# A change to a kernel

A Trainium2 kernel in Tile for eight cores. Each change is traced through the code before it is run; then its result is given, and at the end why.

## The inputs

From the reference program:

~~~python
kernel_name = 'mk_conv_attn_hybrid_d2_conv_nhwc256_r2_eed214'
~~~

The reference program's inputs, by name, type and shape, before any split over the cores:

~~~text
x: bfloat16 [4, 48, 48, 128]
L0_conv_sin: bfloat16 [48, 48, 16]
L0_conv_cos: bfloat16 [48, 48, 16]
L0_conv_mask: bfloat16 [8, 2304, 2304]
L0_conv_Wq: bfloat16 [128, 128]
L0_conv_bq: bfloat16 [128]
L0_conv_Wk: bfloat16 [128, 128]
L0_conv_bk: bfloat16 [128]
L0_conv_Wv: bfloat16 [128, 128]
L0_conv_bv: bfloat16 [128]
L0_conv_dw_w: bfloat16 [5, 5, 1, 128]
L0_conv_dw_b: bfloat16 [128]
L0_conv_Wo: bfloat16 [128, 128]
L0_conv_bo: bfloat16 [128]
L1_attn_Wq: bfloat16 [128, 128]
L1_attn_bq: bfloat16 [128]
L1_attn_Wk: bfloat16 [128, 128]
L1_attn_bk: bfloat16 [128]
L1_attn_Wv: bfloat16 [128, 128]
L1_attn_bv: bfloat16 [128]
L1_ffn_Wr: bfloat16 [128, 8]
L1_ffn_br: bfloat16 [8]
L1_ffn_W1: bfloat16 [8, 128, 256]
L1_ffn_b1: bfloat16 [8, 256]
L1_ffn_W2: bfloat16 [8, 256, 128]
L1_ffn_b2: bfloat16 [8, 128]
L1_ffn_gamma: bfloat16 [128]
L1_ffn_beta: bfloat16 [128]
~~~

## The kernel

This version passes the check below. Parts that the changes do not touch are left out, as marked.

~~~python
import concourse.bass as bass
import concourse.tile as tile
from concourse import mybir
from concourse.masks import make_identity
DT = mybir.dt
BF = DT.bfloat16
F32 = DT.float32
AF = mybir.ActivationFunctionType
ALU = mybir.AluOpType
AX = mybir.AxisListType
GROUPS = [list(range(8))]
NT = 2304
HS = 31
RT = 62
NTL = 38
# ... lines 16 to 22 stand in the diff
        "L0_conv_mask": (ax, None, None),
        "L0_conv_Wq": (None, ax),
        "L0_conv_Wk": (None, ax),
        "L0_conv_bq": (ax,),
        "L0_conv_bk": (ax,),
        "L0_conv_Wv": (None, ax),
        "L0_conv_bv": (ax,),
        "L0_conv_dw_w": (None, None, None, ax),
        "L0_conv_dw_b": (ax,),
    }
def kernel(tc, ins, outs):
    nc = tc.nc
    pid = nc.partition_id()
    half = pid % 2
    bo = pid // 2
    x = ins["x"]
    xf = x[:, :, :, :].rearrange("b h w c -> (b h w) c")
    outf = outs[0][:, :, :, :].rearrange("b h w c -> (b h w) c")
    const = tc.sbuf_pool(name="const", bufs=1)
    cp = const.__enter__()
    dram = tc.tile_pool(name="dram", bufs=1, space=bass.MemoryType.DRAM)
    dp = dram.__enter__()
    def cct(shape, dtype, name):
        return cp.tile(shape, dtype, name=name)
    ident = cct([128, 128], BF, "ident")
    make_identity(nc, ident[:])
    identf = cct([128, 128], F32, "identf")
    nc.gpsimd.tensor_copy(identf[:], ident[:])
    ones = cct([128, 128], BF, "ones")
    nc.gpsimd.memset(ones[:], 1.0)
    onesf = cct([128, 128], F32, "onesf")
    nc.gpsimd.memset(onesf[:], 1.0)
    eps5 = cct([128, 1], F32, "eps5")
    nc.gpsimd.memset(eps5[:], 1e-5)
    id4 = cct([128, 4, 128], BF, "id4")
    nc.gpsimd.tensor_copy(id4[:], ident[:].unsqueeze(1).to_broadcast([128, 4, 128]))
    mhalf = cct([128, 18], F32, "mhalf")
    nc.gpsimd.memset(mhalf[:], -0.5)
    Osb = cct([128, NPAD], BF, "osb")
# ... lines 62 to 69 stand in the diff
    xoO = cct([128, 9, 128], BF, "xoO")
    LPoO = cct([128, 9, 128], BF, "LPoO")
    wo = cct([128, 128], BF, "wo")
    bor = cct([1, 3, 128], BF, "bor")
    bvr = cct([1, 3, 128], BF, "bvr")
    wqk = cct([128, 3, 128], BF, "wqk")
    brw = cct([1, 4, 128], BF, "brw")
    wT = cct([128, 2, 128], BF, "wT")
    wTd = cct([128, 128], F32, "wTd")
    wT0 = cct([128, 1], F32, "wT0")
    gneg = cct([128, 1], F32, "gneg")
    G = cct([128, 128], BF, "G")
    bqf = cct([128, 1], F32, "bqf")
    gcol = cct([128, 1], F32, "gcol")
    vgb = cct([128, 3, 128], F32, "vgb")
    W1 = cct([128, 8, 256], BF, "W1")
    W2 = cct([128, 8, 2, 128], BF, "W2")
    b1r = cct([16, 128], BF, "b1r")
    b1 = cct([128, 8, 2], F32, "b1")
    b2r = cct([1, 8, 128], BF, "b2r")
    wrb = cct([128, 8], BF, "wrb")
    wr = cct([128, 8], F32, "wr")
    brb = cct([1, 8], BF, "brb")
    br = cct([1, 8], F32, "br")
# ... lines 94 to 100 stand in the diff
    Q = [lc.tile([128, 2, 2, 32], BF, name=f"q{j}") for j in range(NQ)]
    VA = lc.tile([128, 18, 4, 32], BF, name="va")
    C = lc.tile([128, NT], BF, name="c")
    QXN = (15, NTL - 15)
    QX1 = [lc.tile([128, 2, RT * n], BF, name=f"qx{j}") for j, n in enumerate(QXN)]
    dm = lc.tile([128, 2, 32], BF, name="dm")
    mask = ins["L0_conv_mask"]
    def load_kp(t):
        for h in range(2):
            m0 = t * RT + HS * h
            r = min(HS, NT - m0)
            if r > 0:
                nc.sync.dma_start(out=KP[t % NKP][64 * h + 33:64 * h + 33 + r], in_=mask[0, m0:m0 + r, :].unsqueeze(1).to_broadcast([r, 2, NT]))
    pro = tc.sbuf_pool(name="pro", bufs=1)
    pp = pro.__enter__()
    with tc.sbuf_pool(name="pro2", bufs=2) as pp2, tc.psum_pool(name="props", bufs=1) as ps:
        xt = [pp2.tile([128, 18, 128], BF, name=f"xt{b}", bufs=1) for b in range(4)]
        sc2 = pp2.tile([128, 2, 18, 16], BF, name="sc2", bufs=1)
        wsm = pp.tile([128, 2, 16], BF, name="wsm")
        brow = pp.tile([1, 4, 16], BF, name="brow")
        wvh = pp.tile([128, 16], BF, name="wvh")
        dww = pp.tile([25, 16], BF, name="dww")
        def load_x(b, eng):
            eng.dma_start(out=xt[b][:], in_=xf[b * NT:(b + 1) * NT, :].rearrange("(p i) c -> p i c", i=18))
        load_x(0, nc.sync)
        load_x(1, nc.scalar)
        load_x(2, nc.sync)
        for k, nm in enumerate(("L0_conv_cos", "L0_conv_sin")):
            nc.sync.dma_start(out=sc2[:, k], in_=ins[nm][:, :, :].rearrange("h w d -> (h w) d").rearrange("(p i) d -> p i d", i=18))
        load_x(3, nc.scalar)
        nc.scalar.dma_start(out=wsm[:, 0, :], in_=ins["L0_conv_Wq"][:, :])
        nc.scalar.dma_start(out=wsm[:, 1, :], in_=ins["L0_conv_Wk"][:, :])
        for k, nm in enumerate(("L0_conv_bq", "L0_conv_bk", "L0_conv_bv", "L0_conv_dw_b")):
            nc.sync.dma_start(out=brow[:, k, :], in_=ins[nm][:].unsqueeze(0))
        nc.scalar.dma_start(out=wvh[:], in_=ins["L0_conv_Wv"][:, :])
        nc.scalar.dma_start(out=dww[:], in_=ins["L0_conv_dw_w"][:, :, :, :].rearrange("a b o c -> (a b o) c"))
        WB = pp.tile([128, 2, 2, 2, 2, 16], BF, name="WB")
        fl = pp.tile([128, 2, 512], BF, name="fl")
        nc.vector.memset(fl[:, 0], -1.0)
        nc.vector.memset(fl[:, 1], 1.0)
        nc.vector.memset(WB[:], 0.0)
        nc.vector.tensor_copy(KP[0][:].rearrange("p a (b n) -> p (a b) n", n=256),
                              fl[:, 0:1, 0:256].to_broadcast([128, 18, 256]))
        for j in range(2):
            nc.vector.tensor_copy(QX1[j][:].rearrange("p a (b n) -> p (a b) n", n=RT), fl[:, 1:2, 0:RT].to_broadcast([128, 2 * QXN[j], RT]))
        for h in range(2):
            nc.vector.memset(QX1[1][64 * h:64 * h + 32, :, NT - HS - RT * QXN[0]:], 0.0)
        gm = pp.tile([128, 128], F32, name="gm")
        nc.gpsimd.memset(gm[:], 0.25)
        gmv = gm[:].rearrange("p (g f) -> p g f", f=4)
        nc.gpsimd.affine_select(out=gmv, in_=gmv, compare_op=ALU.is_ge, fill=0.0, base=0,
                                pattern=[[-4, 32], [0, 4]], channel_multiplier=1)
        nc.gpsimd.affine_select(out=gmv, in_=gmv, compare_op=ALU.is_ge, fill=0.0, base=3,
                                pattern=[[4, 32], [0, 4]], channel_multiplier=-1)
        nc.gpsimd.memset(VA[:], 0.0)
        nc.gpsimd.memset(VA[:, :, :, 16:17], 1.0)
        WVP = pp.tile([128, 4, 2, 4, 16], BF, name="WVP")
        nc.gpsimd.memset(WVP[:], 0.0)
        VP = pp.tile([128, 53, 52], BF, name="VP")
        nc.gpsimd.memset(VP[:], 0.0)
        for b in range(4):
            nc.gpsimd.tensor_copy(WVP[:, b, :, b, :], wvh[:].unsqueeze(1).to_broadcast([128, 2, 16]))
        dw8 = pp.tile([25, 8, 16], BF, name="dw8")
        nc.gpsimd.tensor_copy(dw8[:], dww[:].unsqueeze(1).to_broadcast([25, 8, 16]))
        wr4 = pp.tile([128, 2, 2, 16], BF, name="wr4")
        BR = pp.tile([1, 4, 8, 16], BF, name="BR")
        br4 = pp.tile([1, 2, 2, 16], BF, name="br4")
        def rot4(dst, src, eng):
            for s, f in ((0, 1.0), (1, 0.25)):
                eng.tensor_scalar_mul(dst[:, 0, s, :], src[:, s, :], f)
                d2 = dst[:, 1, s, :].rearrange("p (i two) -> p i two", two=2)
                s2 = src[:, s, :].rearrange("p (i two) -> p i two", two=2)
                eng.tensor_scalar_mul(d2[:, :, 0], s2[:, :, 1], -f)
                eng.tensor_scalar_mul(d2[:, :, 1], s2[:, :, 0], f)
        mv = pp.tile([128, 4, 2], F32, name="mv")
        xT = [pp.tile([128, 128, 18], BF, name=f"xT{b}") for b in range(4)]
        xn = [xT[b][:].rearrange("c p i -> c (p i)") for b in range(4)]
        CS = [pp2.tile([128, 128, 18], BF, name=f"CS{k}", bufs=1) for k in range(2)]
        def batch_in(b):
            st = pp2.tile([128, 6, 6], F32, name="st")
            for g in range(3):
                tp = ps.tile([128, 6, 128], BF, name="tp", tag="tp", bufs=4)
                for i in range(6):
                    nc.tensor.transpose(tp[:, i, :], xt[b][:, g * 6 + i, :], ident[:])
                for s in range(2):
                    nc.vector.bn_stats(st[:, g * 2 + s, :], tp[:, s * 3:(s + 1) * 3, :].rearrange("c i p -> c (i p)"))
                nc.scalar.copy(xT[b][:, :, g * 6:(g + 1) * 6], tp[:].rearrange("c i p -> c p i"))
            nc.vector.bn_aggr(mv[:, b, :], st[:].rearrange("p a b -> p (a b)"))
        def tables(k):
            sc8 = pp2.tile([128, 18, 8, 16], BF, name="sc8", bufs=1)
            nc.vector.tensor_copy(sc8[:], sc2[:, k].unsqueeze(2).to_broadcast([128, 18, 8, 16]))
            for g in range(3):
                tp = ps.tile([128, 6, 128], BF, name="tp", tag="tp", bufs=4)
# ... lines 194 to 249 stand in the diff
                    for j in js:
                        nc.sync.dma_start(out=KP[j][64 * h:64 * h + 32, p, a:b], in_=C[64 + 32 * p:96 + 32 * p, a:b])
        def spread_q(j):
            a = RT * QXN[0] * j
# ... lines 254 to 260 stand in the diff
            ab = []
            for r in range(2):
                pj = ps.tile([128, 512], F32, name=f"pj{r}", tag=f"pj{r}")
                for e in range(2):
                    for s in range(2):
# ... lines 266 to 273 stand in the diff
                spread_q(0)
# ... lines 275 to 281 stand in the diff
        dwT = pp.tile([128, 3, 5], F32, name="dwT")
        wpv = wps[:, 0:25].rearrange("p (a b) -> p a b", b=5)
        nc.gpsimd.memset(dwT[:, 2, :], 0.0)
        for j in range(3):
            nc.vector.tensor_copy(dwT[0:64, j, :], wpv[0:64, 2 * j])
            if j < 2:
                nc.vector.tensor_copy(dwT[64:128, j, :], wpv[64:128, 2 * j + 1])
        DG = pp.tile([128, 3, 5, 64], BF, name="DG")
        id2 = pp.tile([128, 64], BF, name="id2")
        nc.gpsimd.tensor_copy(id2[0:64], ident[0:64, 0:64])
        nc.gpsimd.tensor_copy(id2[64:128], ident[64:128, 64:128])
        for j in range(3):
            for kx in range(5):
                nc.scalar.mul(DG[:, j, kx, :], id2[:], dwT[:, j, kx:kx + 1])
        LPs = pp.tile([128, 1152], BF, name="LPs")
    def load_weights():
        nc.gpsimd.dma_start(out=wo[:], in_=ins["L0_conv_Wo"][:, :])
        nc.gpsimd.dma_start(out=bor[:], in_=ins["L0_conv_bo"][:].unsqueeze(0).unsqueeze(0).to_broadcast([1, 3, 128]))
        nc.gpsimd.dma_start(out=bvr[:], in_=ins["L1_attn_bv"][:].unsqueeze(0).unsqueeze(0).to_broadcast([1, 3, 128]))
        for k, nm in enumerate(("L1_attn_Wq", "L1_attn_Wk", "L1_attn_Wv")):
            nc.gpsimd.dma_start(out=wqk[:, k, :], in_=ins[nm][:, :])
        for k, nm in enumerate(("L1_attn_bq", "L1_attn_bv", "L1_ffn_gamma", "L1_ffn_beta")):
            nc.gpsimd.dma_start(out=brw[:, k, :], in_=ins[nm][:].unsqueeze(0))
# ... lines 305 to 307 left out
        nc.gpsimd.dma_start(out=b2r[:], in_=ins["L1_ffn_b2"][:, :].unsqueeze(0))
        nc.gpsimd.dma_start(out=wrb[:], in_=ins["L1_ffn_Wr"][:, :])
        nc.gpsimd.dma_start(out=brb[:], in_=ins["L1_ffn_br"][:].unsqueeze(0))
        nc.gpsimd.dma_start(out=xo[:], in_=xf[bass.ds(bo * NT, NT), :].rearrange("(i p) c -> p i c", p=128))
        nc.gpsimd.dma_start(out=xoO[:], in_=xf[bass.ds(pid * 1152, 1152), :].rearrange("(p i) c -> p i c", i=9))
    def vproj_tok(pool, b):
        pv = pool.tile([128, 18, 16], F32, name="pvv", tag="aux")
        for i in range(18):
            nc.tensor.matmul(pv[:, i, :], lhsT=xn[b][:, i * 128:(i + 1) * 128], rhs=wvh[:], start=True, stop=True)
        nc.scalar.copy(VA[:, :, b, 0:16], pv[:])
    def lepe_items(pool):
        out = []
        for c in range(6):
            def vproj(c=c):
                pj = pool.tile([128, 8, 48], F32, name="lv", tag="aux")
                for b in range(4):
                    nc.tensor.matmul(pj[:].rearrange("p a b -> p (a b)"), lhsT=WVP[:, b].rearrange("p a b d -> p (a b d)"),
                                     rhs=xn[b][:, c * 384:(c + 1) * 384], start=b == 0, stop=b == 3)
                nc.scalar.activation(VP[0:64, 2 + c * 8:10 + c * 8, 2:50], pj[0:64], AF.Identity, bias=bcol[0:64, 2:3])
                nc.scalar.activation(VP[64:128, 1 + c * 8:9 + c * 8, 2:50], pj[64:128], AF.Identity, bias=bcol[64:128, 2:3])
            out.append(vproj)
        for q in range(12):
            def conv(q=q):
                pj = pool.tile([128, 2, 48], F32, name="lc", tag="aux")
                for k in range(15):
                    j, kx = divmod(k, 5)
                    for c in range(2):
                        y0 = 24 * c + 2 * q + 2 * j
                        nc.tensor.matmul(pj[64 * c:64 * c + 64], lhsT=DG[:, j, kx, :], rhs=VP[:, y0:y0 + 2, kx:kx + 48], start=k == 0, stop=k == 14)
                nc.scalar.activation(LPs[:, q * 96:(q + 1) * 96], pj[:].rearrange("p a b -> p (a b)"), AF.Identity, bias=bcol[:, 4:5])
            out.append(conv)
        def send():
            for c in range(2):
                for b in range(4):
                    nc.sync.dma_start(out=sendP[2 * b:2 * b + 2, :, c * 1152:(c + 1) * 1152].rearrange("s d n -> d s n"),
                                      in_=LPs[64 * c + 16 * b:64 * c + 16 * b + 16, :].unsqueeze(1).to_broadcast([16, 2, 1152]))
# ... lines 344 to 348 left out
        def p_wt():
            tp = pool.tile([128, 2, 128], BF, name="tpw", tag="aux")
            for k in range(2):
                nc.tensor.transpose(tp[:, k, :], wqk[:, k, :], ident[:])
# ... lines 353 to 358 left out
        def p_g():
            gp = pool.tile([128, 132], F32, name="gp", tag="aux")
            nc.tensor.matmul(gp[:, 0:128], lhsT=wT[:, 0, :], rhs=wT[:, 1, :], start=True, stop=True)
            nc.tensor.matmul(gp[:, 128:129], lhsT=brw[:, 0, :], rhs=ones[0:1, 0:1], start=True, stop=True)
            nc.scalar.mul(gneg[:], gp[:, 0:1], -1.0)
            nc.scalar.activation(G[:], gp[:, 0:128], AF.Identity, bias=gneg[:])
            nc.scalar.copy(bqf[:], gp[:, 128:129])
        def p_b():
            bp = pool.tile([128, 4, 128], F32, name="bp", tag="aux")
            nc.tensor.matmul(bp[:, 3, 0:1], lhsT=wTd[:], rhs=bqf[:], start=True, stop=True)
            for k in range(3):
                nc.tensor.matmul(bp[:, k, :], lhsT=ones[0:1, :], rhs=brw[:, k + 1, :], start=True, stop=True)
            nc.scalar.copy(vgb[:], bp[:, 0:3])
            nc.scalar.copy(gcol[:], bp[:, 3, 0:1])
        def p_b1():
            bp = pool.tile([128, 16], BF, name="b1p", tag="aux")
            nc.tensor.transpose(bp[:], b1r[:], ident[0:16, 0:16])
            nc.scalar.copy(b1[:].rearrange("p a b -> p (a b)"), bp[:])
        out += [p_wt, p_g, p_b, p_b1]
        return out
# ... lines 379 to 396 stand in the diff
            k += cc.remote_dma_broadcast_einops(LTp[j][:], sendL[j][:], remote_sem=recv, rearrange="R S n -> S R n")
            cc.wait_inc(recv, k, acquire=[OTp[j][:], LTp[j][:]])
    with tc.sbuf_pool(name="pt", bufs=2) as ptp, tc.sbuf_pool(name="mxp", bufs=4) as mp, \
            tc.psum_pool(name="s1", bufs=2) as s1p, tc.psum_pool(name="stp", bufs=3) as stp, \
            tc.psum_pool(name="auxp", bufs=1) as auxp:
        MX, MR, P_, PV_ = {}, {}, {}, {}
        def nset(t):
            return 2 if t * RT + HS < NT else 1
        def build_q(t):
            qj = 0 if t < QXN[0] else 1
            o = (t - QXN[0] * qj) * RT
            nc.gpsimd.tensor_mul(Q[t % NQ][:], QX1[qj][:, :, o:o + 32].unsqueeze(2).to_broadcast([128, 2, 2, 32]),
                                 dm[:].unsqueeze(1).to_broadcast([128, 2, 2, 32]))
        def s1_item(t, c):
            w = 512 if c < 4 else 256
            ns = nset(t)
# ... lines 413 to 415 left out
            for h in range(ns):
                for p in range(2):
                    nc.tensor.matmul(a[64 * p:64 * p + 64, h, 0:w], lhsT=Q[t % NQ][64 * h:64 * h + 64, p].rearrange("k b n -> k (b n)"),
                                     rhs=KP[t % NKP][64 * h:64 * h + 64, p, c * 512:c * 512 + w], start=True, stop=True)
            nc.vector.reduce_max(MX[t][:, 0:ns, c], a[:, 0:ns, 0:w], axis=AX.X)
            if c == 4:
                MR[t] = mp.tile([128, 2], BF, name="m2")
                nc.vector.reduce_max(MR[t][:, 0:ns], MX[t][:, 0:ns], axis=AX.X)
        def tr_item(t):
            ns = nset(t)
            tr = auxp.tile([2, 4, 128], F32, name="tr", tag="aux")
# ... lines 427 to 431 left out
        def st_item(t, k):
# ... lines 433 to 437 left out
            for j in range(nm):
                i = 4 * k + j
                for p in range(2):
                    for h in range(ns):
                        nc.tensor.matmul(aa[h][:, j, 2 * p:2 * p + 2], lhsT=KP[t % NKP][64 * h:64 * h + 64, p, i * 128:(i + 1) * 128],
                                         rhs=Q[t % NQ][64 * h:64 * h + 64, p], start=True, stop=True)
            for h in range(ns):
                nc.scalar.activation(P_[t][:, h, 4 * k:4 * k + nm], aa[h][:, 0:nm], AF.Exp)
            if k == 4 and t + NKP < NTL:
                load_kp(t + NKP)
        def pv_item(t, part):
            ns = nset(t)
            if part == 0:
                PV_[t] = auxp.tile([128, 2, 32], F32, name="pv", tag="aux")
            pv = PV_[t]
            for i in range(9 * part, 9 * part + 9):
                for b in range(4):
                    nc.tensor.matmul(pv[32 * b:32 * b + 32, 0:ns], lhsT=VA[:, i, b, :], rhs=P_[t][:, 0:ns, i, b, :], start=i == 0, stop=i == 17)
            if part == 1:
                nc.scalar.copy(Osb[:, t * RT:t * RT + HS * ns].rearrange("p (s n) -> p s n", s=ns), pv[:, 0:ns, 0:HS])
                if t in PIECE_AT:
                    exchange(PIECE_AT[t])
        PIECE_AT = {-(-n1 // RT) - 1: j for j, (n0, n1) in enumerate(PIECES)}
        LAG = 2
# ... lines 462 to 464 left out
        lep = lepe_items(auxp)
        with tc.manual_schedule(engines={mybir.EngineType.PE}):
            for t in range(NTL + LAG + 1):
                if t == 0:
                    nc.scalar.copy(KP[2][:], KP[0][:])
                    load_kp(2)
                if t == 1:
                    nc.gpsimd.tensor_copy(KP[3][:], KP[0][:])
                    load_kp(3)
                    spread_q(1)
                if t == 3:
                    load_weights()
                if t + AHEAD < NTL:
                    build_q(t + AHEAD)
                for c in range(5):
                    if t < NTL:
# ... lines 481 to 494 stand in the diff
    lp_ = late.__enter__()
    def ct(shape, dtype, name):
        return lp_.tile(shape, dtype, name=name)
    tnT = ct([128, NT], BF, "tnT")
    VB = ct([128, 18, 130], BF, "VB")
    QP = ct([128, 1152], BF, "QP")
    T2o = ct([128, 9, 128], F32, "T2o")
    negrow = ct([1, 512], BF, "negrow")
    nc.gpsimd.memset(negrow[:], -1.0)
    nc.gpsimd.memset(VB[:, :, 128:129], 1.0)
    def ln_rows(pool, src, i0, n, mvv, rr, nm, name, root=False):
        for i in range(i0, i0 + n):
            stt = pool.tile([128, 6], F32, name=name + "st", tag=name + "st", bufs=4)
            nc.vector.bn_stats(stt[:], src(i))
            nc.vector.bn_aggr(mvv[:, i, :], stt[:])
        sl = slice(i0, i0 + n)
        if root:
            nc.scalar.activation(rr[:, sl], mvv[:, sl, 1], AF.Sqrt, bias=eps5[:])
            nc.vector.reciprocal(rr[:, sl], rr[:, sl])
        else:
            nc.vector.tensor_scalar_add(rr[:, sl], mvv[:, sl, 1], 1e-5)
            nc.gpsimd.tensor_tensor(rr[:, sl], rr[:, sl], mhalf[:, sl], ALU.pow)
        if nm is None:
            return
        nc.vector.scalar_tensor_tensor(nm[:, sl], mvv[:, sl, 0], -1.0, rr[:, sl], ALU.mult, ALU.mult)
    AT = ct([128, NT], BF, "AT")
    ATo = ct([128, 9, 128], BF, "ATo")
    with tc.sbuf_pool(name="p2", bufs=1) as pp, tc.psum_pool(name="p2t", bufs=5) as tps, tc.psum_pool(name="p2m", bufs=3) as mmp:
        tn = pp.tile([128, 18, 128], BF, name="tn")
        R1 = pp.tile([8, 128], BF, name="R1")
        mvv = pp.tile([128, 18, 2], F32, name="mvv")
        rr = pp.tile([128, 18], F32, name="rr")
        nm = pp.tile([128, 18], F32, name="nm")
        tt = {}
        def prefill(g):
            tt[g] = tps.tile([128, 3, 128], F32, name="tt")
            nc.tensor.matmul(tt[g][:].rearrange("p a b -> p (a b)"), lhsT=ident[:], rhs=xo[:, g * 3:g * 3 + 3, :].rearrange("p a b -> p (a b)"), start=True, stop=False, skip_group_check=True)
            nc.tensor.matmul(tt[g][:].rearrange("p a b -> p (a b)"), lhsT=ones[0:1, :], rhs=bor[:].rearrange("o a b -> o (a b)"), start=False, stop=False, skip_group_check=True)
# ... lines 533 to 549 stand in the diff
            for k in range(k0, k0 + nk):
                nc.tensor.matmul(tile_of(k), lhsT=AT[:, k * 128:(k + 1) * 128], rhs=wo[:], start=False, stop=True, skip_group_check=True)
        def stB(j, k0, nk):
            ln_rows(pp, tile_of, k0, nk, mvv, rr, nm, "l1", root=True)
        def stC(j, k0, nk):
            for k in range(k0, k0 + nk):
                if k % 3 == 1:
                    nc.vector.tensor_scalar(tn[:, k, :], tile_of(k), rr[:, k:k + 1], nm[:, k:k + 1], ALU.mult, ALU.add)
                else:
                    nc.scalar.activation(tn[:, k, :], tile_of(k), AF.Identity, bias=nm[:, k:k + 1], scale=rr[:, k:k + 1])
            tp = mmp.tile([128, 3, 128], BF, name="tp2", tag="mm")
            for i in range(nk):
                nc.tensor.transpose(tp[:, i, :], tn[:, k0 + i, :], ident[:])
            nc.scalar.copy(tnT[:, k0 * 128:(k0 + nk) * 128], tp[:, 0:nk].rearrange("p a b -> p (a b)"))
        def stD(j, k0, nk):
            vp = mmp.tile([128, 3, 128], F32, name="vp", tag="mm")
            for i in range(nk):
# ... lines 567 to 586 stand in the diff
    u = ct([128, 9, 128], F32, "u")
    ub = ct([128, 9, 128], BF, "ub")
    uT = ct([128, 1152], BF, "uT")
    ssum = ct([128, 1], F32, "ssum")
    sall = ct([128, 8, 1], F32, "sall")
    with tc.sbuf_pool(name="p3", bufs=2) as pp, tc.psum_pool(name="p3s1", bufs=3) as s1p, \
            tc.psum_pool(name="p3st", bufs=3) as stp, tc.psum_pool(name="p3pv", bufs=1) as pvp, tc.psum_pool(name="p3m", bufs=1) as mmp:
        mv2 = pp.tile([128, 9, 2], F32, name="mv2", bufs=1)
        rr2 = pp.tile([128, 9], F32, name="rr2", bufs=1)
        nm2 = pp.tile([128, 9], F32, name="nm2", bufs=1)
        M_, P3, PV3 = {}, {}, {}
        def max_items(g):
            out = []
            M_[g] = pp.tile([128, 3, 5], F32, name="m")
            m = M_[g]
            def big(j, c):
                a = s1p.tile([128, 512], F32, name="a", tag="a")
                nc.tensor.matmul(a[:], lhsT=QP[:, (g * 3 + j) * 128:(g * 3 + j + 1) * 128], rhs=tnT[:, c * 512:(c + 1) * 512], start=True, stop=True)
                nc.vector.reduce_max(m[:, j, c:c + 1], a[:], axis=AX.X)
            def rest(js):
                a = s1p.tile([128, 2, 256], F32, name="a", tag="a")
                for e, j in enumerate(js):
                    nc.tensor.matmul(a[:, e, :], lhsT=QP[:, (g * 3 + j) * 128:(g * 3 + j + 1) * 128], rhs=tnT[:, 2048:2304], start=True, stop=True)
                nc.vector.reduce_max(m[:, js[0]:js[-1] + 1, 4], a[:, 0:len(js), :], axis=AX.X)
# ... lines 611 to 616 left out
        def t2o_item(g):
            tp = mmp.tile([128, 3, 128], F32, name="to", tag="m")
            tpf = tp[:].rearrange("p a b -> p (a b)")
            nc.tensor.matmul(tpf, lhsT=ident[:], rhs=xoO[:, g * 3:g * 3 + 3, :].rearrange("p a b -> p (a b)"), start=True, stop=False, skip_group_check=True)
            nc.tensor.matmul(tpf, lhsT=ones[0:1, :], rhs=bor[:].rearrange("o a b -> o (a b)"), start=False, stop=False, skip_group_check=True)
            nc.tensor.matmul(tpf, lhsT=ones[0:1, :], rhs=bvr[:].rearrange("o a b -> o (a b)"), start=False, stop=False, skip_group_check=True)
# ... lines 623 to 627 left out
        def max_row(g):
            m2 = pp.tile([128, 3], BF, name="m2")
            nc.vector.reduce_max(m2[:], M_[g][:], axis=AX.X)
            mr = mmp.tile([1, 3, 128], F32, name="mr", tag="m")
            for j in range(3):
                nc.tensor.matmul(mr[:, j, :], lhsT=m2[:, j:j + 1], rhs=ident[:], start=True, stop=True)
            nc.scalar.copy(QP[0:1, g * 384:(g + 1) * 384], mr[:].rearrange("o a b -> o (a b)"))
        def st3(g, i):
# ... lines 636 to 638 left out
            nc.tensor.matmul(st[:], lhsT=tnT[:, i * 128:(i + 1) * 128], rhs=QP[:, g * 384:(g + 1) * 384], start=True, stop=True)
            nc.scalar.activation(P3[g][:, i, :], st[:], AF.Exp)
# ... lines 641 to 647 left out
        def fin3(g):
            pv = PV3[g]
            rl = pp.tile([128, 3, 1], F32, name="rl")
            nc.vector.reciprocal(rl[:], pv[:, :, 128:129])
            for j in range(3):
                k = g * 3 + j
                nc.vector.scalar_tensor_tensor(T2o[:, k, :], pv[:, j, 0:128], rl[:, j, :], T2o[:, k, :], ALU.mult, ALU.add)
            ln_rows(pp, lambda i: T2o[:, i, :], g * 3, 3, mv2, rr2, nm2, "l2")
            for k in range(g * 3, g * 3 + 3):
                nc.scalar.activation(ub[:, k, :], T2o[:, k, :], AF.Identity, bias=nm2[:, k:k + 1], scale=rr2[:, k:k + 1])
                nc.vector.tensor_scalar(u[:, k, :], T2o[:, k, :], rr2[:, k:k + 1], nm2[:, k:k + 1], ALU.mult, ALU.add)
        def tr3(g):
            tp = mmp.tile([128, 3, 128], BF, name="tp3", tag="m")
            for i in range(3):
                nc.tensor.transpose(tp[:, i, :], ub[:, g * 3 + i, :], ident[:])
            nc.vector.tensor_copy(uT[:, g * 384:(g + 1) * 384], tp[:].rearrange("p a b -> p (a b)"))
        with tc.manual_schedule(engines={mybir.EngineType.PE}):
# ... lines 665 to 684 left out
            for i in range(9):
                nc.tensor.matmul(sp[:], lhsT=ub[:, i, :], rhs=ones[:, 0:1], start=i == 0, stop=i == 8)
# ... lines 687 to 692 left out
    with tc.sbuf_pool(name="p4", bufs=1) as pp, tc.psum_pool(name="p4ps", bufs=2) as ps:
        nc.gpsimd.tensor_add(T2o[:], T2o[:], vgb[:, 2:3, :].to_broadcast([128, 9, 128]))
# ... lines 695 to 697 left out
        nc.vector.tensor_scalar_mul(m5[:, 0:4], m5[:, 0:4], 1.0 / NT)
        nc.vector.tensor_copy(m5[:, 4:5], m5[:, bass.ds(bo, 1)])
        lp = ps.tile([5, 8], F32, name="lp", tag="mm")
        nc.tensor.matmul(lp[:], lhsT=m5[:], rhs=wr[:], start=True, stop=False)
        nc.tensor.matmul(lp[:], lhsT=onesf[0:1, 0:5], rhs=br[:], start=False, stop=True)
        def softmax(src, np_, w, name, scale=None):
            mxx = pp.tile([np_, 1], F32, name=name + "m")
            nc.vector.tensor_reduce(mxx[:], src, op=ALU.max, axis=AX.X, negate=True)
            e = pp.tile([np_, w], F32, name=name + "e")
            s = pp.tile([np_, 1], F32, name=name + "s")
            nc.scalar.activation(e[:], src, AF.Exp, bias=mxx[:], accum_out=s[:])
            nc.vector.reciprocal(s[:], s[:])
# ... lines 710 to 713 left out
        nc.gpsimd.tensor_scalar(sel[:, 1:2], identf[0:5, 4:5], -float(NT), float(NT), ALU.mult, ALU.add)
        rw = softmax(lp[:], 5, 8, "sa")
        rp = ps.tile([1, 2, 8], F32, name="rp", tag="mm")
# ... lines 717 to 719 left out
        nc.vector.reciprocal(sc[:], rp[:, 1, :])
        nc.vector.tensor_scalar(sc[:], sc[:], 1440.0, 1.0, ALU.mult, ALU.min)
# ... lines 722 to 730 left out
        nc.scalar.activation(tw[:], mv8[:, 0:2], AF.Exp, bias=nmx[:], accum_out=tws[:])
# ... lines 732 to 745 left out
        nc.vector.reciprocal(tws[:], tws[:])
        nc.vector.tensor_scalar_mul(tw[:], tw[:], tws[:])
        wp = ps.tile([128, 2], F32, name="wp", tag="mm")
        nc.tensor.matmul(wp[:], lhsT=onesf[0:1, :], rhs=tw[:], start=True, stop=True)
        nc.vector.tensor_copy(twb[:], wp[:])
        for k, e in enumerate(es):
# ... lines 752 to 760 left out
        mine = [pp.tile([128, n, 128], BF, name=f"mine{g}") for g, (k0, n) in enumerate(CH)]
        every = [pp.tile([128, 8, n * 128], BF, name=f"every{g}") for g, (k0, n) in enumerate(CH)]
        def hidden(g):
            for f in range(4):
                hp = ps.tile([128, 384], F32, name="hp", tag="hp", bufs=4)
                nc.tensor.matmul(hp[:], lhsT=W1s[:, f // 2, (f % 2) * 128:(f % 2 + 1) * 128], rhs=uT[:, g * 384:(g + 1) * 384], start=True, stop=True)
                nc.scalar.activation(HT[:, f, g * 384:(g + 1) * 384], hp[:], AF.Gelu, bias=b1s[:, f // 2, f % 2:f % 2 + 1])
        YP = {}
        def second(g):
            YP[g] = ps.tile([128, 3, 128], F32, name="yp", tag="yp", bufs=2)
            for i in range(3):
# ... lines 772 to 774 left out
                nc.tensor.matmul(YP[g][:, i, :], lhsT=ones[0:1, :], rhs=b2s[:], start=False, stop=True)
        def norm(g):
            k0, n = CH[g]
            gs = slice(k0, k0 + n)
            nc.vector.tensor_add(R[:, gs, :], YP[g][:], u[:, gs, :])
            ln_rows(pp, lambda i: R[:, i, :], k0, n, mv3, rr3, None, "l3", root=True)
            for k in range(k0, k0 + n):
                nc.vector.scalar_tensor_tensor(Z[:, k, :], R[:, k, :], mv3[:, k, 0:1], vgb[:, 1, :], ALU.subtract, ALU.mult)
                nc.vector.scalar_tensor_tensor(mine[g][:, k - k0, :], Z[:, k, :], rr3[:, k:k + 1], T2o[:, k, :], ALU.mult, ALU.add)
        ov = outf.rearrange("(r p i) c -> p r (i c)", r=8, p=128)
        with tc.collective(replica_groups=GROUPS, shared_outs=[e[:] for e in every], sems=3) as cc:
# ... lines 786 to 788 left out
            with tc.manual_schedule(engines={mybir.EngineType.PE, mybir.EngineType.Activation}):
# ... lines 790 to 800 left out
        for g, (k0, n) in enumerate(CH):
# ... lines 802 to 805 left out
~~~

## The check

Each version is built for the chip and then run in the instruction-level simulator with its race detector on. The run must end, and the outputs must be finite and agree with the reference within bounds. A version can fail by a data race, a semaphore race, a deadlock, NaN or inf, wrong values, a read of memory that it has not written, or a refusal by the build. The simulator fills memory that was never written with NaN and refuses most reads of bytes that still belong to an earlier tile. Tile gives a tile its slot at its first write; tiles of one tag take their slots in the order in which the code first writes them, while other ready work may be reordered; a deadlock over slots is found when the kernel is built.

## Change 1, to the kernel above

~~~diff
--- before.py
+++ after.py
@@ -16,7 +16,8 @@
 NPAD = RT * NTL
 NKP = 4
 NQ = 8
-PIECES = [(0, 2176), (2176, 2304)]
+PIECES = [(0, 1664), (1664, 2176), (2176, 2304)]
+NP = len(PIECES)
 def input_shard_spec():
     ax = ("core_a", "core_b", "hbm")
     return {
@@ -62,8 +63,8 @@
     LPo = cct([128, NT], BF, "LPo")
     OTp = [cct([128, n1 - n0], BF, f"OT{j}") for j, (n0, n1) in enumerate(PIECES)]
     LTp = [cct([8, n1 - n0], BF, f"LT{j}") for j, (n0, n1) in enumerate(PIECES)]
-    Lr = cct([128, 136], BF, "Lr")
-    Rr = cct([128, 136], BF, "Rr")
+    Lr = [cct([128, (n1 - n0) // 16], BF, f"Lr{j}") for j, (n0, n1) in enumerate(PIECES[:-1])]
+    Rr = [cct([128, (n1 - n0) // 16], BF, f"Rr{j}") for j, (n0, n1) in enumerate(PIECES[:-1])]
     E8 = cct([8, 8, 16], BF, "E8")
     nc.gpsimd.tensor_copy(E8[:], ident[0:8, 0:8].unsqueeze(2).to_broadcast([8, 8, 16]))
     xo = cct([128, 18, 128], BF, "xo")
@@ -94,7 +95,7 @@
     sendP = dp.tile([8, 16, NT], BF, name="sendP")
     sendO = [dp.tile([8, 16, n1 - n0], BF, name=f"sendO{j}") for j, (n0, n1) in enumerate(PIECES)]
     sendL = [dp.tile([8, n1 - n0], BF, name=f"sendL{j}") for j, (n0, n1) in enumerate(PIECES)]
-    tmpL = dp.tile([8, PIECES[0][1]], BF, name="tmpL")
+    tmpL = [dp.tile([8, n1 - n0], BF, name=f"tmpL{j}") for j, (n0, n1) in enumerate(PIECES[:-1])]
     loopc = tc.sbuf_pool(name="loopc", bufs=1)
     lc = loopc.__enter__()
     KP = [lc.tile([128, 2, NT], BF, name=f"kp{j}") for j in range(NKP)]
@@ -194,56 +195,57 @@
                 for i in range(6):
                     nc.tensor.transpose(tp[:, i, :], sc8[:, g * 6 + i].rearrange("p a d -> p (a d)"), ident[:])
                 nc.scalar.copy(CS[k][:, :, g * 6:(g + 1) * 6], tp[:].rearrange("c i p -> c p i"))
-        batch_in(0)
-        tables(0)
-        batch_in(1)
-        tables(1)
-        batch_in(2)
-        nc.gpsimd.memset(dm[:], 0.0)
-        dsum = pp.tile([128, 2], F32, name="dsum")
-        for h in range(2):
-            r = slice(64 * h, 64 * h + 32)
-            nc.vector.reduce_sum(dsum[r, :], ident[r, r].rearrange("p (b d) -> p b d", d=16), axis=AX.X)
-            nc.gpsimd.tensor_copy(dm[r, :, 0:HS], dsum[r, :].unsqueeze(2).to_broadcast([32, 2, HS]))
-            nc.gpsimd.tensor_copy(dm[64 * h + 32:64 * h + 64, :, 0:HS], ident[64 * h + 32:64 * h + 64, 64 * h + 33:64 * h + 64].unsqueeze(1).to_broadcast([32, 2, HS]))
-        rot4(wr4, wsm, nc.vector)
-        for b in range(2):
-            nc.vector.tensor_copy(WB[:, :, :, b, b, :], wr4[:])
-        rot4(br4, brow, nc.vector)
-        for r in range(2):
-            nc.vector.tensor_copy(BR[:, r].rearrange("p (s b) d -> p s b d", s=2), br4[:, r].unsqueeze(2).to_broadcast([1, 2, 4, 16]))
-        nc.vector.tensor_copy(BR[:, 2], brow[:, 2:3, :].to_broadcast([1, 8, 16]))
-        nc.vector.tensor_copy(BR[:, 3], brow[:, 3:4, :].to_broadcast([1, 8, 16]))
-        bps = ps.tile([128, 4], F32, name="bps", tag="small")
-        for k in range(4):
-            nc.tensor.matmul(bps[:, k:k + 1], lhsT=BR[:, k].rearrange("p a b -> p (a b)"), rhs=ones[0:1, 0:1], start=True, stop=True)
-        bcol = pp.tile([128, 5], F32, name="bcol")
-        nc.vector.tensor_copy(bcol[:, 0:4], bps[:])
-        nc.vector.tensor_add(bcol[:, 4:5], bcol[:, 2:3], bcol[:, 3:4])
-        batch_in(3)
-        me = pp.tile([128, 2, 4], F32, name="me")
-        nc.vector.tensor_mul(me[:, 1, :], mv[:, :, 0], mv[:, :, 0])
-        nc.vector.tensor_copy(me[:, 0, :], mv[:, :, 0])
-        nc.vector.tensor_add(me[:, 1, :], me[:, 1, :], mv[:, :, 1])
-        gps = ps.tile([128, 8], F32, name="gps", tag="small")
-        nc.tensor.matmul(gps[:], lhsT=gm[:], rhs=me[:].rearrange("p a b -> p (a b)"), start=True, stop=True)
-        ga = pp.tile([128, 2, 4], F32, name="ga")
-        nc.vector.tensor_copy(ga[:].rearrange("p a b -> p (a b)"), gps[:])
-        vr = pp.tile([128, 4], F32, name="vr")
-        nc.vector.tensor_mul(vr[:], ga[:, 0, :], ga[:, 0, :])
-        nc.vector.tensor_sub(vr[:], ga[:, 1, :], vr[:])
-        rs = pp.tile([128, 4], F32, name="rs")
-        nc.scalar.activation(rs[:], vr[:], AF.Sqrt, bias=eps5[:])
-        nc.vector.reciprocal(rs[:], rs[:])
-        nmr = pp.tile([128, 4], F32, name="nmr")
-        nc.vector.scalar_tensor_tensor(nmr[:], ga[:, 0, :], -1.0, rs[:], ALU.mult, ALU.mult)
-        for lo, hi in ((0, 768), (768, NT)):
-            for b in (3, 0, 1, 2):
-                xs = xn[b][:, lo:hi]
-                if b == 3:
-                    nc.scalar.activation(xs, xs, AF.Identity, bias=nmr[:, b:b + 1], scale=rs[:, b:b + 1])
-                else:
-                    nc.vector.tensor_scalar(xs, xs, rs[:, b:b + 1], nmr[:, b:b + 1], ALU.mult, ALU.add)
+        with tc.manual_schedule(engines={mybir.EngineType.PE, mybir.EngineType.DVE, mybir.EngineType.Activation}):
+            batch_in(0)
+            batch_in(1)
+            tables(0)
+            batch_in(2)
+            tables(1)
+            nc.gpsimd.memset(dm[:], 0.0)
+            dsum = pp.tile([128, 2], F32, name="dsum")
+            for h in range(2):
+                r = slice(64 * h, 64 * h + 32)
+                nc.vector.reduce_sum(dsum[r, :], ident[r, r].rearrange("p (b d) -> p b d", d=16), axis=AX.X)
+                nc.gpsimd.tensor_copy(dm[r, :, 0:HS], dsum[r, :].unsqueeze(2).to_broadcast([32, 2, HS]))
+                nc.gpsimd.tensor_copy(dm[64 * h + 32:64 * h + 64, :, 0:HS], ident[64 * h + 32:64 * h + 64, 64 * h + 33:64 * h + 64].unsqueeze(1).to_broadcast([32, 2, HS]))
+            rot4(wr4, wsm, nc.vector)
+            for b in range(2):
+                nc.vector.tensor_copy(WB[:, :, :, b, b, :], wr4[:])
+            rot4(br4, brow, nc.vector)
+            for r in range(2):
+                nc.vector.tensor_copy(BR[:, r].rearrange("p (s b) d -> p s b d", s=2), br4[:, r].unsqueeze(2).to_broadcast([1, 2, 4, 16]))
+            nc.vector.tensor_copy(BR[:, 2], brow[:, 2:3, :].to_broadcast([1, 8, 16]))
+            nc.vector.tensor_copy(BR[:, 3], brow[:, 3:4, :].to_broadcast([1, 8, 16]))
+            bps = ps.tile([128, 4], F32, name="bps", tag="small")
+            for k in range(4):
+                nc.tensor.matmul(bps[:, k:k + 1], lhsT=BR[:, k].rearrange("p a b -> p (a b)"), rhs=ones[0:1, 0:1], start=True, stop=True)
+            bcol = pp.tile([128, 5], F32, name="bcol")
+            nc.vector.tensor_copy(bcol[:, 0:4], bps[:])
+            nc.vector.tensor_add(bcol[:, 4:5], bcol[:, 2:3], bcol[:, 3:4])
+            batch_in(3)
+            me = pp.tile([128, 2, 4], F32, name="me")
+            nc.vector.tensor_mul(me[:, 1, :], mv[:, :, 0], mv[:, :, 0])
+            nc.vector.tensor_copy(me[:, 0, :], mv[:, :, 0])
+            nc.vector.tensor_add(me[:, 1, :], me[:, 1, :], mv[:, :, 1])
+            gps = ps.tile([128, 8], F32, name="gps", tag="small")
+            nc.tensor.matmul(gps[:], lhsT=gm[:], rhs=me[:].rearrange("p a b -> p (a b)"), start=True, stop=True)
+            ga = pp.tile([128, 2, 4], F32, name="ga")
+            nc.vector.tensor_copy(ga[:].rearrange("p a b -> p (a b)"), gps[:])
+            vr = pp.tile([128, 4], F32, name="vr")
+            nc.vector.tensor_mul(vr[:], ga[:, 0, :], ga[:, 0, :])
+            nc.vector.tensor_sub(vr[:], ga[:, 1, :], vr[:])
+            rs = pp.tile([128, 4], F32, name="rs")
+            nc.scalar.activation(rs[:], vr[:], AF.Sqrt, bias=eps5[:])
+            nc.vector.reciprocal(rs[:], rs[:])
+            nmr = pp.tile([128, 4], F32, name="nmr")
+            nc.vector.scalar_tensor_tensor(nmr[:], ga[:, 0, :], -1.0, rs[:], ALU.mult, ALU.mult)
+            for lo, hi in ((0, 768), (768, NT)):
+                for b in (3, 0, 1, 2):
+                    xs = xn[b][:, lo:hi]
+                    if b == 3:
+                        nc.scalar.activation(xs, xs, AF.Identity, bias=nmr[:, b:b + 1], scale=rs[:, b:b + 1])
+                    else:
+                        nc.vector.tensor_scalar(xs, xs, rs[:, b:b + 1], nmr[:, b:b + 1], ALU.mult, ALU.add)
         def spread(a, b, js):
             for h in range(2):
                 for p in range(2):
@@ -254,7 +256,7 @@
             for h in range(2):
                 e = min(a + RT * QXN[j], NT - HS * h)
                 for p in range(2):
-                    nc.gpsimd.dma_start(out=QX1[j][64 * h:64 * h + 32, p, 0:e - a], in_=C[32 * p:32 * p + 32, a + HS * h:e + HS * h])
+                    (nc.scalar if j == 0 else nc.gpsimd).dma_start(out=QX1[j][64 * h:64 * h + 32, p, 0:e - a], in_=C[32 * p:32 * p + 32, a + HS * h:e + HS * h])
         load_kp(0)
         chunks = [(c * 512, min(512, NT - c * 512)) for c in range(5)]
         for c0, cw in chunks:
@@ -266,8 +268,13 @@
                         for p in range(2):
                             nc.tensor.matmul(pj[64 * s + 32 * p:64 * s + 32 * p + 32, 0:cw], lhsT=WB[:, r, s, e].rearrange("p b d -> p (b d)"),
                                              rhs=xn[2 * p + e][:, c0:c0 + cw], start=e == 0, stop=e == 1)
-                t = pp2.tile([128, 512], F32, name=f"ab{r}", bufs=3)
-                nc.vector.scalar_tensor_tensor(t[:, 0:cw], pj[:, 0:cw], bcol[:, r:r + 1], CS[r][:].rearrange("c p i -> c (p i)")[:, c0:c0 + cw], ALU.add, ALU.mult)
+                t = pp2.tile([128, 512], F32, name=f"ab{r}", bufs=2)
+                cs = CS[r][:].rearrange("c p i -> c (p i)")[:, c0:c0 + cw]
+                if r == 0 or c0 == 2048:
+                    nc.vector.scalar_tensor_tensor(t[:, 0:cw], pj[:, 0:cw], bcol[:, r:r + 1], cs, ALU.add, ALU.mult)
+                else:
+                    nc.scalar.activation(t[:, 0:cw], pj[:, 0:cw], AF.Identity, bias=bcol[:, r:r + 1])
+                    nc.gpsimd.tensor_mul(t[:, 0:cw], t[:, 0:cw], cs)
                 ab.append(t)
             nc.vector.tensor_add(C[:, c0:c0 + cw], ab[0][:, 0:cw], ab[1][:, 0:cw])
             if c0 == 512:
@@ -275,7 +282,7 @@
                 spread(0, 1024, [0])
         spread(1024, NT, [0])
         nc.vector.tensor_copy(KP[1][:, :, 0:1024], KP[0][:, :, 0:1024])
-        nc.gpsimd.tensor_copy(KP[1][:, :, 1024:], KP[0][:, :, 1024:])
+        spread(1024, NT, [1])
         load_kp(1)
         wps = ps.tile([128, 32], BF, name="wps", tag="small")
         nc.tensor.transpose(wps[:, 0:25], dw8[:].rearrange("p a d -> p (a d)"), ident[0:25, 0:25])
@@ -379,18 +386,18 @@
     def exchange(j):
         n0, n1 = PIECES[j]
         n = n1 - n0
-        lsrc = Osb[16:128:32, n0:n1]
-        ldst = (tmpL if j == 0 else sendL[j])[:].rearrange("(b s) n -> b s n", s=2)
-        nc.gpsimd.dma_start(out=ldst, in_=lsrc.unsqueeze(1).to_broadcast([4, 2, n]))
-        if j == 0:
-            nc.gpsimd.dma_start(out=Lr[:], in_=tmpL[:].rearrange("b (a f) -> (b a) f", a=16))
+        last = j == NP - 1
+        ldst = (sendL[j] if last else tmpL[j])[:].rearrange("(b s) n -> b s n", s=2)
+        nc.gpsimd.dma_start(out=ldst, in_=Osb[16:128:32, n0:n1].unsqueeze(1).to_broadcast([4, 2, n]))
+        if not last:
+            nc.gpsimd.dma_start(out=Lr[j][:], in_=tmpL[j][:].rearrange("b (a f) -> (b a) f", a=16))
         for b in range(4):
             nc.gpsimd.dma_start(out=sendO[j][2 * b:2 * b + 2].rearrange("s d n -> d s n"),
-                              in_=Osb[32 * b:32 * b + 16, n0:n1].unsqueeze(1).to_broadcast([16, 2, n]))
-        if j == 0:
+                                in_=Osb[32 * b:32 * b + 16, n0:n1].unsqueeze(1).to_broadcast([16, 2, n]))
+        if not last:
             with nc.allow_low_precision("bf16 softmax scale"):
-                nc.vector.reciprocal(Rr[:], Lr[:])
-            nc.gpsimd.dma_start(out=sendL[j][:].rearrange("b (a f) -> (b a) f", a=16), in_=Rr[:])
+                nc.vector.reciprocal(Rr[j][:], Lr[j][:])
+            nc.gpsimd.dma_start(out=sendL[j][:].rearrange("b (a f) -> (b a) f", a=16), in_=Rr[j][:])
         with tc.collective(replica_groups=GROUPS, shared_outs=[OTp[j][:], LTp[j][:]], sems=1) as cc:
             (recv,) = cc.sems
             k = cc.remote_dma_broadcast_einops(OTp[j][:], sendO[j][:], remote_sem=recv, rearrange="R S c n -> S (R c) n")
@@ -481,14 +488,17 @@
                         s1_item(t, c)
                     if LAG <= t < NTL + LAG:
                         st_item(t - LAG, c)
-                    if t == 0 and c < 4:
-                        vproj_tok(auxp, c)
+                    if t in (1, 2) and c in (3, 4):
+                        vproj_tok(auxp, 2 * (t - 1) + c - 3)
                     if c == 0 and t >= 3 and lep:
                         lep.pop(0)()
                     if c == 1 and 1 <= t <= NTL:
                         tr_item(t - 1)
-                    if c in (2, 3) and t >= LAG + 1:
-                        pv_item(t - LAG - 1, c - 2)
+                    cv = (2, 3) if t < NTL else (0, 0)
+                    if t >= LAG + 1:
+                        for part in range(2):
+                            if cv[part] == c:
+                                pv_item(t - LAG - 1, part)
     pro.__exit__(None, None, None)
     loopc.__exit__(None, None, None)
     late = tc.sbuf_pool(name="late", bufs=1)
@@ -533,17 +543,17 @@
             for i in range(3):
                 k = g * 3 + i
                 nc.tensor.matmul(tt[g][:, i, :], lhsT=LPo[:, k * 128:(k + 1) * 128], rhs=wo[:], start=False, stop=False, skip_group_check=True)
-        segs = [(0, 0, 3), (0, 3, 3), (0, 6, 3), (0, 9, 3), (0, 12, 3), (0, 15, 2), (1, 17, 1)]
+        segs = [(0, 0, 3), (0, 3, 3), (0, 6, 3), (0, 9, 3), (0, 12, 1), (1, 13, 2), (1, 15, 2), (2, 17, 1)]
         def tile_of(k):
             return tt[k // 3][:, k % 3, :]
         def stA(j, k0, nk):
             n0 = PIECES[j][0]
             lo, hi = k0 * 128, (k0 + nk) * 128
             w = hi - lo
-            if j == 1:
+            if j == NP - 1:
                 with nc.allow_low_precision("bf16 softmax scale"):
-                    nc.vector.reciprocal(R1[:], LTp[1][:])
-            rsrc = LTp[0][:, lo:hi] if j == 0 else R1[:]
+                    nc.vector.reciprocal(R1[:], LTp[j][:])
+            rsrc = LTp[j][:, lo - n0:hi - n0] if j < NP - 1 else R1[:]
             bc = mmp.tile([128, 384], F32, name="bc", tag="mm")
             nc.tensor.matmul(bc[:, 0:w], lhsT=E8[:].rearrange("p a b -> p (a b)"), rhs=rsrc, start=True, stop=True)
             nc.vector.tensor_tensor(AT[:, lo:hi], OTp[j][:, lo - n0:hi - n0], bc[:, 0:w], ALU.mult)
@@ -567,20 +577,23 @@
                 k = k0 + i
                 nc.tensor.matmul(vp[:, i, :], lhsT=tnT[:, k * 128:(k + 1) * 128], rhs=wqk[:, 2, :], start=True, stop=True)
             nc.scalar.copy(VB[:, k0:k0 + nk, 0:128], vp[:, 0:nk])
-        for g in range(5):
-            prefill(g)
-        for step in range(len(segs) + 3):
-            if step == 4:
-                prefill(5)
-            for d, f in ((0, stA), (1, stB), (2, stC), (3, stD)):
-                if 0 <= step - d < len(segs):
-                    f(*segs[step - d])
+        with tc.manual_schedule(engines={mybir.EngineType.PE, mybir.EngineType.DVE, mybir.EngineType.Activation}):
+            for g in range(5):
+                prefill(g)
+            for step in range(len(segs) + 3):
+                if step == 5:
+                    prefill(5)
+                for d, f in ((3, stD), (2, stC), (0, stA), (1, stB)):
+                    if 0 <= step - d < len(segs):
+                        f(*segs[step - d])
         tnO = pp.tile([128, 9, 128], BF, name="tnO")
         nc.vector.tensor_copy(tnO[:], tnT[:, bass.ds(half * 1152, 1152)].rearrange("c (p i) -> c i p", i=9))
         for g in range(3):
             qp_ = mmp.tile([128, 384], F32, name="qp", tag="mm")
             nc.tensor.matmul(qp_[:], lhsT=G[:], rhs=tnO[:, g * 3:(g + 1) * 3, :].rearrange("c a b -> c (a b)"), start=True, stop=True)
             nc.scalar.activation(QP[:, g * 384:(g + 1) * 384], qp_[:], AF.Identity, bias=gcol[:])
+        wexp = pp.tile([1, 1], F32, name="wexp")
+        nc.scalar.activation(wexp[:], QP[0:1, 0:1], AF.Exp)
         nc.gpsimd.tensor_copy(tnT[0:1, 0:2048].rearrange("o (a n) -> o a n", n=512), negrow[:].unsqueeze(1).to_broadcast([1, 4, 512]))
         nc.gpsimd.tensor_copy(tnT[0:1, 2048:2304], negrow[:, 0:256])
     nc.gpsimd.tensor_copy(ATo[:], AT[:, bass.ds(half * 1152, 1152)].rearrange("c (p i) -> c i p", i=9))
~~~

### Trace

1. Diff by hunk, no judgement:
 - `PIECES` becomes three ranges, `NP = 3`.
 - `Lr`, `Rr`, `tmpL` become lists, one per piece except the last.
 - The statistics block goes under `manual_schedule` for PE, DVE and Activation. `batch_in` and `tables` are reordered (PSUM tags `tp`, `small`; SBUF `sc8`, `st`).
 - `spread_q(0)` moves to the scalar queue.
 - `ab{r}` drops to `bufs=2`. For r = 1, chunks before 2048 go through ScalarE and then GpSimd.
 - `KP[1][:, :, 1024:]` is filled by `spread(1024, NT, [1])` instead of a GpSimd copy from `KP[0]`.
 - `exchange` is indexed by piece.
 - `vproj_tok` moves to t = 1, 2. The two `pv_item` parts move to c = 0 after the last t (tag `aux`).
 - `segs` gets eight entries, phase 2 goes under a manual schedule, and `prefill(5)` moves to step 5.
 - A new `wexp` reads `QP[0:1, 0:1]`.

2. Do the piece sizes fit? The widths are 1664, 512 and 128. `Lr[0]` is [128, 104], since 1664 / 16 = 104, and `Lr[1]` is [128, 32]. The view `"b (a f) -> (b a) f"` with a=16 on [8, n] gives 128 rows of those lengths. `sendL[j]` has the same view. `tmpL[j]` exists for j = 0 and 1 only, and `last` selects `sendL[2]` for j = 2. Shapes agree.

3. Are the columns of `Osb` written when `exchange` reads them? `PIECE_AT` gives ceil(1664/62) - 1 = 26, ceil(2176/62) - 1 = 35 and 37. After t = 26 columns up to 1674 are written, after t = 35 up to 2232, and t = 37 writes 2294 to 2325. Each range is covered by `nc.scalar.copy(Osb[:, t * RT:...` issued just before `exchange(PIECE_AT[t])`.

4. Can the first manual block wait on itself? `tp` has four slots of 1536 bytes per partition, one bank each. With `pj0`, `pj1` and `small` that is seven of eight banks. Every `tp` is read by `bn_stats` and `scalar.copy`, or by the copy alone, in the same loop trip. `sc8` of `tables(1)` waits for the transposes of `tables(0)`, which stand earlier in PE order. `bps` is read by `tensor_copy(bcol[:, 0:4], bps[:])` before `gps` takes the `small` slot. Each wait points backwards in the written order, so no cycle follows.

5. Is the new r = 1 path legal? `pj` is PSUM, read by ScalarE into SBUF `t`. `nc.gpsimd.tensor_mul(t[:, 0:cw], t[:, 0:cw], cs)` has only SBUF operands, so the rule that GpSimd cannot touch PSUM holds. The value stays (pj + bias) * cs. With two slots per tag, chunk 2 needs `tensor_add` of chunk 0, which is earlier. Closed.

6. Who writes `KP[1]` now? The row layout comes first. `KP[0]` is filled on all 128 partitions with -1.0 by `tensor_copy(KP[0]... fl[:, 0:1, 0:256]...)`: 18 × 256 = 4608 = 2 × 2304 elements, the whole row. `spread` then overwrites partitions 64h to 64h+31. `load_kp` overwrites `64 * h + 33:64 * h + 33 + r`, with r = 31, so partitions 33–63 and 97–127. Partitions 32 and 96 are touched by neither and keep -1.0.
 Before the change both halves of `KP[1]` were full 128-partition copies of `KP[0]`, so 32 and 96 came along. After it, `KP[1][:, :, 0:1024]` is still a full copy. For columns 1024 to 2303:
 - `spread(1024, NT, [1])` writes `KP[j][64 * h:64 * h + 32, p, a:b]`, that is partitions 0–31 and 64–95.
 - `load_kp(1)` has t = 1: m0 = 62 and 93, r = 31 both times, so partitions 33–63 and 97–127.
 Partitions 32 and 96, both p planes, columns 1024 to 2303, have no writer.

7. Could another line fill them? The printed prologue names `KP[1]` only in these lines and in `spread` with `js`; the other calls of `spread` shown in the diff pass `[0]`. `KP[2]` and `KP[3]` are whole copies of `KP[0]`, made at t = 0 and t = 1 of the loop, and do not touch `KP[1]`. The recurring `load_kp(t + NKP)` writes mask rows again, never 32 or 96. Lines 462 to 464 and the bodies of `tr_item` and `st_item` are partly left out; they stand in the loop section, and nothing printed there suggests an initialisation of `KP[1]`.

8. Are these rows read? At t = 1 `s1_item` multiplies `lhsT=Q[1][64 * h:64 * h + 64, p]` by `KP[1][64 * h:64 * h + 64, p, c * 512:c * 512 + w]`. The contraction covers partitions 0–63 and 64–127, rows 32 and 96 included. For c = 0 and 1 the columns are below 1024 and written. At c = 2 (columns 1024–1535) the moving operand holds the unwritten rows. In `dm`, partition 64h+32 takes a slice of `ident` row 64h+32 that starts one column past the diagonal, so the Q factor there is 0. A zero weight does not help: 0 times NaN is NaN. `loopc` opens when no SBUF pool has yet been closed, so the bytes are fresh and NaN-filled rather than another tile's.
 The read is certain on every schedule, since no ordering supplies a writer. It repeats at t = 5, 9 and on, and in `st_item` for i ≥ 8.

9. The loop's `aux` slot: `vproj_tok` gives b = 0, 1 at t = 1 and 2, 3 at t = 2. The first `pv_item(0)` runs at t = 3, after all four. Part 0 at c = 2 and part 1 at c = 3 have no other `aux` tile between them for t ≥ 3, as `tr_item` is at c = 1 and `lep` at c = 0. For t ≥ 38 both parts run at c = 0 after `lep`, and `P_[t-3]` was completed in the previous trip. No cycle here.

10. Phase 2: segments 0–4 cover k 0–12 (columns to 1664), 5 and 6 cover 13–16 (1664–2176), 7 covers 17. `LTp[j][:, lo - n0:hi - n0]` gives 0:256 and 256:512 for j = 1, in bounds. `prefill(5)` at step 5 needs `tt[0]` free. Its last reader is `stC` of segment 0 at step 2; the first need of `tt[5]` is `stA` of segment 6 at step 6. The slots of `mm` are released inside each stage. `tt[4]` is shared by segments 4 and 5, with accumulation into disjoint columns without a new start, so no bits are cleared. Closed.

11. `wexp` is an SBUF-to-SBUF Exp of one element of `QP`, written just before by `scalar.activation`. The later write of `QP[0:1]` is ordered as a tracked write after read. Harmless.

12. Weighing: the slot, shape and piece checks close. The fault of steps 6 to 8 remains and is met at t = 1, c = 2, before any exchange: the matmul reads two partitions of `KP[1]` that nothing wrote. The NaN in scores and output would be its consequence, so the forecast names the unwritten read, with NaN as the alternative label.

Verdict before the run: it reads memory that it has not written, or goes out of bounds (chance of passing: 4 in 100).

### Result

The version read memory that it had not written, or went out of bounds.

~~~text
concourse.bass_interp.WorkerFailure: Worker process crashed during simulation: 1 (exit code 1), 2 (exit code 1), 3 (exit code 1), 4 (exit code 1), 5 (exit code 1), 6 (exit code 1), 7 (exit code 1), 8 (exit code 1)
Worker 1 raised RuntimeError: Attempt to read data for sbuf tensor kp1_175 (id: 52) accessed memory that's partially uninitialized
(The other workers' errors are in this exception's `raised`, and on stderr.)
~~~

## Trying a fix

Steps 6 to 8 found this fault. The message's `kp1_175` is `KP[1]`, partly uninitialized: partitions 32 and 96, columns 1024 to 2303. The repair keeps `spread(1024, NT, [1])` and supplies -1.0 there, the value that `KP[0]`, `KP[2]` and `KP[3]` hold in those rows.

~~~diff
--- before.py
+++ after.py
@@ -283,4 +283,6 @@
         spread(1024, NT, [0])
         nc.vector.tensor_copy(KP[1][:, :, 0:1024], KP[0][:, :, 0:1024])
+        for h in range(2):
+            nc.vector.memset(KP[1][64 * h + 32:64 * h + 33, :, 1024:], -1.0)
         spread(1024, NT, [1])
         load_kp(1)
~~~

With the two memsets every partition of columns 1024 to 2303 in `KP[1]` has a writer: the spread, the mask load or the memset, on disjoint rows. No space is added, and both memsets start at a quadrant boundary. The remaining risk is a second fault hidden behind the early crash: the third exchange with its semaphores, or the manual order of phase 2. Steps 9 and 10 found no cycle there, so a pass is likely. Chance of passing: 85 in 100.

The patched version passed the check.

The run confirms that the two rows were the only fault the check met: the patched version passed, though it was not run on a chip. The two memsets cure the fault and keep the spread and the rest of the change; nothing of it is given up. The forecast's "Steps 9 and 10 found no cycle there" reaches too far: those steps treat slots and phase 2, not the semaphores of the third exchange. No hunk is proven alone.

## Why change 1 failed

The deciding rule comes from the check: every byte that a matmul reads must have been written, also where its weight is zero. Before the change the full-partition copy from `KP[0]` carried the constant rows along.

A chip would probably be harmed too (not run): it would multiply leftover SBUF bytes. `dm` gives these rows weight 0 in `s1_item`, harmless unless the bytes are NaN or inf. In `st_item` the row probably subtracts the maximum, as `negrow` and `max_row` do later; the writer of that Q row is left out.

The trace in hindsight. Steps 6 and 8 decided it, and they hold. Step 7 rested partly on left-out bodies; the message and the passing run with two added memsets settle that nothing there fills these rows before the read. Step 8 gave only the zero weight in `dm`, which leaves open the row's use in `st_item`. The patched version keeps the slot, piece and phase-2 edits, so the closures in steps 4, 5, 9, 10 and 11 are supported in the simulator. No second fault showed.

To carry over. When a whole-tile copy is replaced by partial writes, list the partitions and columns each remaining writer covers and compare them with all that later instructions read, here the full contraction range of the matmul, constant rows included.
